# A change to a kernel

A Trainium2 kernel in Tile. Each change is traced through the code before it is run; then its result is given, and at the end why.

## The inputs

The reference program's inputs, by name, type and shape:

~~~text
L0_attn_x: float32 [8, 512, 128]
L0_attn_W_q: float32 [128, 128]
L0_attn_b_q: float32 [128]
L0_attn_W_k: float32 [128, 128]
L0_attn_b_k: float32 [128]
L0_attn_W_v: float32 [128, 128]
L0_attn_b_v: float32 [128]
L0_attn_W_o: float32 [128, 128]
L0_attn_b_o: float32 [128]
L0_attn_rel_k_table: float32 [5, 8]
L0_attn_rel_v_table: float32 [5, 8]
L0_ffn_Wqkv: float32 [6, 128, 3072]
L0_ffn_q_scale: float32 [6, 64]
L0_ffn_k_scale: float32 [6, 64]
L0_ffn_Wo: float32 [6, 1024, 128]
L0_ffn_ln_g: float32 [6, 128]
L0_ffn_ln_b: float32 [6, 128]
L0_ffn_W1: float32 [6, 128, 682]
L0_ffn_b1: float32 [6, 682]
L0_ffn_W2: float32 [6, 341, 128]
L0_ffn_b2: float32 [6, 128]
~~~

## The kernel

This version passes the check below.

~~~python
import math
from contextlib import ExitStack
import numpy as np
import concourse.bass as bass
import concourse.tile as tile
from concourse import mybir
from concourse._compat import with_exitstack
from concourse.masks import make_identity
F32 = mybir.dt.float32
F32R = mybir.dt.float32r
BF16 = mybir.dt.bfloat16
I32 = mybir.dt.int32
AF = mybir.ActivationFunctionType
ALU = mybir.AluOpType
AX = mybir.AxisListType
PSUM = bass.MemoryType.PSUM
P = 128
B, S, E = 8, 512, 128
NT = S // P
NEG = -1.0e30
AH, AD = 16, 8
VW = AH * (AD + 1) + 32 - (AD + 1)
INV = 1.0 / math.sqrt(AD)
PSA = (2, 3, 2)
GROUPS = (((0, 1, 2, 3),), ((0, 1), (2, 3)), ((0,), (1,), (2,), (3,)), ((0,), (1,), (2,), (3,)))
RING = 5
LAG = 4
READY = 13
ENG = dict(ou="A", qs="P", ks="P", mask="P", p6=9)
EARLY = ((6 * 44, 8, 9), (8 * 44 + 9, 2, 9))
DEPTH = 6
H, D = 16, 64
INNER = H * D
W = 32
ORDERS = (
    "p0 p1 v0 f s0 w2 + p2 f p3 q0 f f q1 s1 w2 k0 v1 w1 a0 r a1 w1 k1 v2 v3",
    "p0 s0 w2 p1 p2 v0 q0 f p3 f + f q1 s1 w2 k0 v1 w1 a0 r a1 w1 k1 v2 v3 f",
    "p0 p1 s0 w2 v0 v1 f p2 q0 q1 p3 s1 w2 k0 w1 + a0 r a1 w1 k1 v2 v3",
    "p0 p1 s0 w2 v0 f p2 q0 + q1 p3 v1 s1 w2 k0 w1 a0 r a1 w1 k1 v2 v3",
)
AHEAD = {17 - t: ("table", (t,)) for t in range(NT)}
AHEAD |= {28 - 3 * c: ("projection", (c,)) for c in range(4)}
PSB = (2, 6)
VAR = {'Z': '', 'N': '', 'C': '0', 'D': 0, 'hl': 'P', 'xl': 'P', 'fl': 'P', 'v': 'AAAA', 'q': 'AA', 'k': 'AA', 'pr': 'P', 'R5': 0, 'lo2': 'V'}
NW = P // W
QK_SCALE = 8.0
DFF = int(E * 4 * 2 / 3)
FCH = [(c, min(P, DFF - c)) for c in range(0, DFF, P)]
LN_EPS = 1e-5
LATE = ((slice(0, E // 2), 0), (slice(E // 2, E), 1))
RSQRT = float(0x5F3759DF)
def rsqrt(nc, y, x, t, s=None):
    v = nc.vector
    v.tensor_scalar(y.bitcast(I32), x.bitcast(I32), -0.5, RSQRT, ALU.mult, ALU.add)
    v.tensor_mul(t, x, y)
    v.tensor_mul(t, t, y)
    if s is None:
        v.scalar_tensor_tensor(t, t, -10 / 3, t, ALU.add, ALU.mult)
    else:
        v.tensor_scalar_add(s, t, -10 / 3)
        v.tensor_mul(t, t, s)
    v.scalar_tensor_tensor(y, t, 5.0, y, ALU.add, ALU.mult)
    v.tensor_mul(t, x, y)
    v.scalar_tensor_tensor(t, t, -0.5 * (3 / 8) ** 3, y, ALU.mult, ALU.mult)
    v.scalar_tensor_tensor(y, t, 1.5 * (3 / 8), y, ALU.add, ALU.mult)
@with_exitstack
def kernel_body(ctx: ExitStack, tc: tile.TileContext, i: dict, out: bass.AP):
    nc = tc.nc
    const = ctx.enter_context(tc.tile_pool(name="const", bufs=1))
    state = ctx.enter_context(tc.tile_pool(name="state", bufs=1))
    ident = const.tile([P, P], F32, name="ident")
    make_identity(nc, ident)
    ident_b = const.tile([P, P], BF16, name="ident_b")
    nc.vector.tensor_copy(ident_b, ident)
    xt = state.tile([P, B, S + 1], F32, name="xt")
    nc.vector.memset(xt[:, :, 0:1], 0.0)
    spare = {}
    layers = local_layers(tc, i, ident, ident_b, xt, out, spare)
    rel_attention(tc, i, ident, ident_b, xt, out, layers, spare)
    for _ in layers:
        pass
@with_exitstack
def rel_attention(ctx: ExitStack, tc, i, ident, ident_b, xt, out, layers, spare):
    nc = tc.nc
    next(layers)
    cp = ctx.enter_context(tc.tile_pool(name="a_const", bufs=1))
    p2 = ctx.enter_context(tc.tile_pool(name="a_p2", bufs=2))
    p6 = ctx.enter_context(tc.tile_pool(name="a_p6", bufs=ENG["p6"]))
    p9 = ctx.enter_context(tc.tile_pool(name="a_p9", bufs=9))
    ps_e = ctx.enter_context(tc.tile_pool(name="a_e", bufs=PSA[1], space=PSUM))
    ps_t = ctx.enter_context(tc.tile_pool(name="a_t", bufs=PSA[2], space=PSUM))
    ps_o = ctx.enter_context(tc.tile_pool(name="a_o", bufs=1, space=PSUM))
    spare["pool"] = ps_t
    before = ExitStack()
    bp = before.enter_context(tc.tile_pool(name="a_before", bufs=2, side="right"))
    ps_s = before.enter_context(tc.tile_pool(name="a_s", bufs=PSA[0], space=PSUM, side="right"))
    work = {}
    def rows(x, b):
        return x[b].rearrange("(t p) e -> p t e", p=P)
    def fetch(b):
        x = bp.tile([P, NT, E], F32, name="a_x", bufs=1)
        nc.sync.dma_start(out=x, in_=rows(i["x"], b))
        work[b] = {"x": x, "own": [], "v": [], "kv": [], "q": [], "p": {}}
    def fetch_again(b):
        x = work[b]["x"] = p2.tile([P, NT, E], F32, name="a_res", bufs=1)
        nc.sync.dma_start(out=x, in_=rows(i["x"], b))
        nc.gpsimd.tensor_add(x, x, bias["o"].unsqueeze(1).to_broadcast([P, NT, E]))
    fetch(0)
    weights = cp.tile([P, 4 * E], F32, name="a_weights")
    nc.scalar.dma_start(out=weights, in_=i["a_weights"])
    wqkv, wo = weights[:, : 3 * E], weights[:, 3 * E :]
    given = p2.tile([P, 4 * E + 6 * AD], F32, name="a_biases", tag="a_held", bufs=1)
    nc.sync.dma_start(out=given, in_=i["a_biases"].partition_broadcast(P))
    bias = {n: given[:, k * E : (k + 1) * E] for k, n in enumerate("qkvo")}
    for k, n in enumerate(("k0", "k1", "k2", "v0", "v1", "v2")):
        bias[n] = bp.tile([P, E], F32, name=f"a_bias_{n}", bufs=1)
        nc.gpsimd.tensor_add(
            bias[n].rearrange("p (h d) -> p h d", d=AD),
            bias[n[0]].rearrange("p (h d) -> p h d", d=AD),
            given[:, 4 * E + k * AD : 4 * E + (k + 1) * AD]
            .unsqueeze(1)
            .to_broadcast([P, AH, AD]),
        )
    masks = p2.tile([P, 2 * (P + 1) + 1], F32, name="a_masks", tag="a_res", bufs=1)
    nc.scalar.dma_start(out=masks, in_=i["a_masks"])
    mask_b = bp.tile([P, P + 1], BF16, name="a_mask_b", bufs=1)
    nc.gpsimd.tensor_copy(mask_b, masks[:, : P + 1])
    mask = bp.tile([P, S], F32, name="a_mask", bufs=1)
    nc.gpsimd.memset(mask, 0.0)
    nc.gpsimd.tensor_copy(mask[:, S - P - 1 :], masks[:, : P + 1])
    first = cp.tile([P, 1], F32, name="a_first")
    nc.gpsimd.tensor_copy(first, masks[:, 2 * (P + 1) :])
    kept = [n % RING for n in range(B * NT - 2, B * NT)]
    qz = [
        (cp if n in kept else bp).tile([P, 4, 4, P], F32R, name=f"a_qz{n}", bufs=1)
        for n in range(RING)
    ]
    kTs = [
        (cp if n == (B - 1) % 2 else bp).tile([P, 4, S], F32R, name=f"a_kT{n}", bufs=1)
        for n in range(2)
    ]
    qs, ks = [], []
    for n in range(2):
        t = bp.tile([P, AH, 32], F32, name=f"a_qs{n}", bufs=1)
        nc.gpsimd.memset(t[:, :, 3 * AD :], 0.0)
        qs.append(t)
    for n in range(2):
        t = bp.tile([P, AH, 32], F32, name=f"a_ks{n}", bufs=1)
        nc.gpsimd.memset(t[:, :, 3 * AD :], 0.0)
        nc.gpsimd.memset(t[:, :, 3 * AD : 3 * AD + 2], 1.0)
        ks.append(t)
    vs = [cp.tile([P, NT, VW], F32, name=f"a_v{n}") for n in range(2)]
    for n in "qo":
        kept = cp.tile([P, E], F32, name=f"a_bias_{n}")
        nc.gpsimd.tensor_copy(kept, bias[n])
        bias[n] = kept
    xT = bp.tile([P, S + 1], F32, name="a_xT", bufs=1)
    nc.gpsimd.memset(xT[:, 0:1], 0.0)
    zero = bp.tile([P, 1], F32, name="a_zero", bufs=1)
    nc.gpsimd.memset(zero, 0.0)
    def clear(n):
        for g in range(4):
            rows_of_g = qz[n][:, g].rearrange("p j q -> p (j q)")
            if n:
                nc.scalar.copy(rows_of_g, zero.to_broadcast([P, S]))
            else:
                nc.vector.memset(rows_of_g.bitcast(F32), 0.0)
    def clear_values():
        for v in vs:
            nc.gpsimd.memset(v, 0.0)
            nc.gpsimd.memset(v[:, :, AD : AH * (AD + 1) : AD + 1], 1.0)
    def of_head(v, t):
        return v[:, t, : AH * (AD + 1)].rearrange("p (h d) -> p h d", d=AD + 1)[:, :, 0:AD]
    def heads(t):
        return t.rearrange("p (h d) -> p h d", d=AD)
    def wide(t):
        return t.unsqueeze(2).to_broadcast([P, AH, AD])
    def twice(t):
        return heads(t).unsqueeze(2).to_broadcast([P, AH, 2, AD])
    def turn(src):
        tr = ps_t.tile([P, 4, P], F32, name="a_turn_ps", tag="t")
        for g in range(4):
            nc.tensor.transpose(
                tr[:, g, :], src[:, 4 * g : 4 * g + 4, :].rearrange("p h r -> p (h r)"), ident
            )
        return tr
    latest = {}
    def norm(b):
        x = work[b]["x"]
        bn = bp.tile([P, NT, 6], F32, name="a_bn")
        mv = bp.tile([P, NT, 2], F32, name="a_mv")
        for t in range(NT):
            stats = nc.vector.bn_stats(bn[:, t, :], x[:, t, :])
            if t == 0 and latest:
                tc.add_manual_dep(
                    stats.ins,
                    latest["maxima"].ins.name,
                    mybir.DependencyInfo(mybir.DependencyClass.NoSync, mybir.DependencyReason.DATA),
                    reason="maxima first",
                )
            nc.vector.bn_aggr(mv[:, t, :], bn[:, t, :])
        var = bp.tile([P, NT], F32, name="a_var")
        nc.vector.tensor_scalar_add(var, mv[:, :, 1], LN_EPS)
        rstd = bp.tile([P, NT], F32, name="a_rstd")
        rsqrt(nc, rstd, var, bp.tile([P, NT], F32, name="a_rt"))
        for t in range(NT):
            nc.vector.tensor_scalar(
                x[:, t, :], x[:, t, :], mv[:, t, 0:1], rstd[:, t : t + 1], ALU.subtract, ALU.mult
            )
    def turn_x(b):
        tr = ps_t.tile([P, NT, P], F32, name="a_xn_ps", tag="t")
        for t in range(NT):
            nc.tensor.transpose(tr[:, t, :], work[b]["x"][:, t, :], ident)
        nc.scalar.copy(xT[:, 1 : S + 1], tr.rearrange("p t q -> p (t q)"))
        for r, c in LATE:
            nc.scalar.copy(xt[r, b, c : c + S], tr[r])
    def project(b, t):
        w = work[b]
        ps = ps_t.tile([P, 3, E], F32, name="a_tok_ps", tag="t")
        nc.tensor.matmul(
            ps.rearrange("p a e -> p (a e)"),
            lhsT=xT[:, 1 + t * P : 1 + (t + 1) * P],
            rhs=wqkv,
            start=True,
            stop=True,
        )
        ps1 = ps_t.tile([P, 2, E], F32, name="a_tok1_ps", tag="t")
        nc.tensor.matmul(
            ps1.rearrange("p a e -> p (a e)"),
            lhsT=xT[:, t * P : (t + 1) * P],
            rhs=wqkv[:, E:],
            start=True,
            stop=True,
        )
        q = bp.tile([P, E], F32, name="a_q")
        nc.vector.tensor_add(q, ps[:, 0, :], bias["q"])
        k0 = bp.tile([P, E], F32, name="a_k0", bufs=1)
        nc.vector.tensor_add(k0, ps[:, 1, :], bias["k0"])
        kv = bp.tile([P, 2, E], F32, name="a_kv", bufs=4)
        nc.scalar.copy(kv, ps[:, 1:3, :])
        kv1 = bp.tile([P, 2, E], F32, name="a_kv1", bufs=4)
        nc.scalar.copy(kv1, ps1)
        w["kv"].append((kv, kv1))
        qr, kr = qs[t % 2], ks[t % 2]
        hi = qr[:, :, 0 : 2 * AD].rearrange("p h (a d) -> p h a d", a=2)
        nc.scalar.copy(hi.bitcast(F32R), twice(q))
        (nc.gpsimd if ENG["qs"]=="P" else nc.vector).tensor_sub(qr[:, :, 2 * AD : 3 * AD].bitcast(F32R), heads(q), qr[:, :, 0:AD])
        hi = kr[:, :, 0 : 4 * AD].rearrange("p h (a d) -> p h a d", a=4)[:, :, 0:3:2, :]
        nc.scalar.copy(hi.bitcast(F32R), twice(k0))
        (nc.gpsimd if ENG["ks"]=="P" else nc.vector).tensor_sub(kr[:, :, AD : 2 * AD].bitcast(F32R), heads(k0), kr[:, :, 0:AD])
        w["q"].append(q)
    def own(b, t):
        w = work[b]
        q, (kv, kv1) = w["q"][t], w["kv"][t]
        k1 = bp.tile([P, E], F32, name="a_k1", tag="a_k1", bufs=1)
        k2 = bp.tile([P, E], F32, name="a_k2", bufs=1)
        nc.gpsimd.tensor_add(k1, kv1[:, 0, :], bias["k1"])
        nc.gpsimd.tensor_add(k2, kv[:, 0, :], bias["k2"])
        s = p9.tile([P, 3, AH], F32, name="a_s", bufs=12)
        nc.gpsimd.tensor_mul(k1, k1, q)
        nc.gpsimd.tensor_mul(k2, k2, q)
        nc.vector.tensor_reduce(s[:, 1, :], heads(k1), AX.X, ALU.add)
        nc.vector.tensor_reduce(s[:, 2, :], heads(k2), AX.X, ALU.add)
        if t == 0:
            nc.vector.tensor_scalar_add(s[:, 1, :], s[:, 1, :], first)
        w["own"].append(s)
    def rows_of(b, t):
        return qz[(NT * b + t) % RING]
    def turn_q(b, t):
        q = bp.tile([P, 4, P], F32, name="a_qT", bufs=1)
        nc.scalar.copy(q.bitcast(F32R), turn(qs[t % 2]))
        for j in range(4):
            r = slice(32 * j, 32 * j + 32)
            nc.sync.dma_start(
                out=rows_of(b, t)[r, :, j, :].bitcast(F32), in_=q[r]
            )
    def turn_k(b, t):
        w = work[b]
        if t == 0:
            w["kT"] = kTs[b % 2]
        nc.scalar.copy(w["kT"][:, :, t * P : (t + 1) * P], turn(ks[t % 2]))
    def maxima(b, t, g):
        w = work[b]
        s = w["own"][t]
        n = (t + 1) * P
        m = {1: 4, 2: 2, 3: 1, 4: 1}[t + 1]
        first_key = max(t * P - 1, 0)
        width = n - first_key
        for j in range(0, 4, m):
            sc = ps_s.tile([P, S], F32, name="a_sc_ps")
            sc = sc[:, : m * n].rearrange("p (a k) -> p a k", a=m)
            if m > 1:
                nc.tensor.matmul(
                    sc[:, :, first_key:],
                    lhsT=ident_b,
                    rhs=mask_b[:, P + 1 - width :].unsqueeze(1).to_broadcast([P, m, width]),
                    start=True,
                    stop=False,
                    skip_group_check=True,
                )
            for a in range(m):
                nc.tensor.matmul(
                    sc[:, a, :],
                    lhsT=rows_of(b, t)[:, g, j + a, :],
                    rhs=w["kT"][:, g, :n],
                    start=m == 1,
                    stop=a == m - 1,
                    skip_group_check=True,
                )
            h = 4 * g + j
            if m > 1:
                latest["maxima"] = nc.vector.reduce_max(s[:, 0, h : h + m], sc, axis=AX.X)
            else:
                latest["maxima"] = nc.vector.tensor_tensor_reduce(
                    out=sc[:, 0, :],
                    in0=sc[:, 0, :],
                    in1=mask[:, S - n :],
                    scale=1.0,
                    scalar=-3.0e38,
                    op0=ALU.add,
                    op1=ALU.max,
                    accum_out=s[:, 0, h : h + 1],
                )
            yield
    def take_off(b, t):
        w = work[b]
        s = w["own"][t]
        nm = bp.tile([P, AH], F32, name="a_nm")
        nc.vector.tensor_reduce(
            nm, s.rearrange("p a h -> p h a"), AX.X, ALU.max, negate=True
        )
        parts = w["parts"] = bp.tile([P, 4, 2, 4], F32, name="a_parts")
        hi, lo = (parts[:, :, n, :].rearrange("p j g -> p g j") for n in range(2))
        of = nm.rearrange("p (g j) -> p g j", j=4)
        nc.vector.tensor_copy(hi.bitcast(F32R), of)
        nc.vector.tensor_sub(lo.bitcast(F32R), of, hi)
        s = s[:, 1:3, :]
        nc.gpsimd.tensor_add(s, s, nm.unsqueeze(1).to_broadcast([P, 2, AH]))
        nc.scalar.activation(s, s, AF.Exp, scale=INV)
    def turn_maxima(b, t):
        tr = ps_t.tile([32, P], F32, name="a_nm_ps", tag="t")
        nc.tensor.transpose(tr, work[b]["parts"].rearrange("p j r g -> p (j r g)"), ident)
        nmT = bp.tile([32, P], F32, name="a_nmT")
        nc.scalar.copy(nmT.bitcast(F32R), tr)
        for j in range(4):
            r = 32 * j + 3 * AD
            nc.sync.dma_start(
                out=rows_of(b, t)[r : r + 2, :, j, :].bitcast(F32),
                in_=nmT[8 * j : 8 * j + 8, :],
            )
    def value(b, t):
        w = work[b]
        kv, kv1 = w["kv"][t]
        nc.gpsimd.tensor_add(of_head(vs[b % 2], t), heads(kv[:, 1, :]), heads(bias["v0"]))
        v = p9.tile([P, E], F32, name="a_vo")
        v1 = bp.tile([P, E], F32, name="a_v1", tag="a_k1", bufs=1)
        s = w["own"][t]
        nc.gpsimd.tensor_add(v, kv1[:, 1, :], bias["v1"])
        nc.gpsimd.tensor_add(v1, kv[:, 1, :], bias["v2"])
        nc.gpsimd.tensor_mul(heads(v), heads(v), wide(s[:, 1, :]))
        nc.gpsimd.tensor_mul(heads(v1), heads(v1), wide(s[:, 2, :]))
        nc.gpsimd.tensor_add(v, v, v1)
        nc.gpsimd.tensor_add(s[:, 0, :], s[:, 1, :], s[:, 2, :])
        w["v"].append(v)
    def exponentials(b, t, g, c):
        w = work[b]
        ps = ps_e.tile([P, 4, P], F32, name="a_st_ps")
        nc.tensor.matmul(
            ps.rearrange("p j q -> p (j q)"),
            lhsT=w["kT"][:, g, c * P : (c + 1) * P],
            rhs=rows_of(b, t)[:, g].rearrange("p j q -> p (j q)"),
            start=True,
            stop=True,
        )
        pr = w["p"][t, g, c] = p6.tile([P, 4, P], F32, name="a_p")
        nc.scalar.activation(pr, ps, AF.Exp, scale=INV)
        n = {t: P, t - 1: 1}.get(c, 0)
        if n:
            nc.gpsimd.affine_select(
                out=pr[:, :, :n],
                in_=pr[:, :, :n],
                pattern=[[0, 4], [1, n]],
                compare_op=ALU.is_ge,
                fill=0.0,
                base=(t - c) * P - 2,
                channel_multiplier=-1,
            )
    def product(b, t, groups):
        w = work[b]
        if groups[0] == 0:
            w["o"] = ps_o.tile([P, 4, P], F32, name="a_o_ps")
        o = w["o"]
        for g in groups:
            for c in range(t + 1):
                pr = w["p"].pop((t, g, c))
                for j in range(4):
                    h = (4 * g + j) * (AD + 1)
                    nc.tensor.matmul(
                        o[32 * j : 32 * j + 32, g, :],
                        lhsT=vs[b % 2][:, c, h : h + 32],
                        rhs=pr[:, j, :],
                        start=c == 0,
                        stop=c == t,
                        skip_group_check=True,
                    )
        if groups[-1] == 3:
            w["sum"] = p2.tile([P, 4, P], F32, name="a_ou")
            nc.scalar.copy(w["sum"], o)
    def join(b, t):
        w = work[b]
        s, v = w["own"][t], w["v"][t]
        tr = ps_t.tile([P, 4, P], F32, name="a_ou_ps", tag="t")
        for g in range(4):
            nc.tensor.transpose(tr[:, g, :], w["sum"][:, g, :], ident)
        got = tr.rearrange("p g (h d) -> p (g h) d", d=32)
        rs = p2.tile([P, AH], F32, name="a_rs")
        nc.vector.tensor_add(rs, got[:, :, AD], s[:, 0, :])
        nc.vector.reciprocal(rs, rs)
        nc.vector.tensor_add(heads(v), got[:, :, 0:AD], heads(v))
        nc.gpsimd.tensor_mul(heads(v), heads(v), wide(rs))
    def turn_joined(b):
        w = work[b]
        tr = ps_t.tile([P, NT, P], F32, name="a_oT_ps", tag="t")
        for t in range(NT):
            nc.tensor.transpose(tr[:, t, :], w["v"][t], ident)
        w["oT"] = p2.tile([P, NT, P], F32, name="a_oT", tag="a_held", bufs=1)
        nc.scalar.copy(w["oT"], tr)
    def give(b):
        w = work.pop(b)
        y = ps_t.tile([P, NT, E], F32, name="a_y_ps", tag="t")
        for t in range(NT):
            nc.tensor.matmul(y[:, t, :], lhsT=w["oT"][:, t, :], rhs=wo, start=True, stop=True)
        x = w["x"]
        nc.vector.tensor_add(x, x, y)
        nc.sync.dma_start(out=rows(out, b), in_=x)
    units = 44
    starts = (0, 4, 12, 28, units)
    due, exps = {}, {}
    def at(u, step, *args):
        due.setdefault(u, []).append((step, args))
    e = 0
    for b in range(B):
        u = units * b
        if b:
            at(u - 40, fetch, b)
        at(u - 34, norm, b)
        at(u - 23, turn_x, b)
        for t in range(NT):
            v = u + starts[t]
            at(v - 19, project, b, t)
            at(v - 13, own, b, t)
            at(v - 12, turn_q, b, t)
            at(v - 9, turn_k, b, t)
            v = u + starts[t + 1]
            at(v - 1, take_off, b, t)
            at(v + 6, turn_maxima, b, t)
            at(v + 7, value, b, t)
            e = max(e, v + READY)
            for groups in GROUPS[t]:
                for g in groups:
                    for c in range(t + 1):
                        exps[e] = b, t, g, c
                        e += 1
                at(e - 1 + LAG, product, b, t, groups)
            at(e + 5, join, b, t)
            if t == 2:
                at(e, fetch_again, b)
        at(e + 8, turn_joined, b)
        at(e + 12, give, b)
    at(units * B + 8, before.close)
    for start, step, count in EARLY:
        for n in range(count):
            at(start + step * n, next, layers)
    for n, u in enumerate((-19, -15, -7, 0, 5)):
        at(u, clear, n)
    at(-8, clear_values)
    def maxima_of(b):
        for t in range(NT):
            for g in range(4):
                yield from maxima(b, t, g)
    maxs = iter(())
    with tc.manual_schedule(engines={nc.tensor.engine}):
        for u in range(min(due), max(due) + 1):
            if u in exps:
                exponentials(*exps[u])
            todo = due.get(u, [])
            for step, args in todo:
                if step is product:
                    step(*args)
            b, k = divmod(u, units)
            if k == 0 and 0 <= b < B:
                maxs = maxima_of(b)
            next(maxs, None)
            for step, args in todo:
                if step is not product:
                    step(*args)
def local_layers(tc, i, ident, ident_b, xt, out, spare):
    with ExitStack() as ctx:
        yield from steps_of_layers(ctx, tc, i, ident, ident_b, xt, out, spare)
def steps_of_layers(ctx, tc, i, ident, ident_b, xt, out, spare):
    nc = tc.nc
    def pool(name, bufs, **kw):
        return ctx.enter_context(tc.tile_pool(name=name, bufs=bufs, reuse_waits="tile", **kw))
    wp = pool("b_w", 2, side="right")
    w1p = pool("b_w1", 1, side="right")
    w3p = pool("b_w3", 3, side="right")
    last = {}
    def eng(c):
        return nc.gpsimd if c == "P" else nc.vector
    def ecopy(c):
        return nc.scalar.copy if c == "A" else nc.vector.tensor_copy
    def in_turn(step):
        ins = step.ins
        if "any" in last:
            tc.add_manual_dep(
                ins,
                last["any"].name,
                mybir.DependencyInfo(mybir.DependencyClass.NoSync, mybir.DependencyReason.DATA),
                reason="one table at a time",
            )
        last["any"] = ins
    def split(hi, lo, x, lo_engine=None):
        nc.scalar.copy(hi, x)
        (lo_engine or nc.vector).tensor_sub(lo, x, hi.bitcast(F32))
    def root_tile(n):
        x = spare["pool"].tile([P, 2, n], F32, name="root_ps", tag=spare.get("tag", "t"))
        return x[:, 0], x[:, 1]
    def product(ps, lhs, rhs):
        (ah, al), (bh, bl) = lhs, rhs
        nc.tensor.matmul(ps, lhsT=ah, rhs=bh, start=True, stop=False)
        nc.tensor.matmul(ps, lhsT=ah, rhs=bl, start=False, stop=False)
        nc.tensor.matmul(ps, lhsT=al, rhs=bh, start=False, stop=True)
    def load(l):
        w = {}
        w["1"] = [p2.tile([P, 2 * DFF], F32R, name=f"w1_{k}", bufs=1) for k in ("hi", "lo")]
        for c in range(0, 2 * DFF, DFF):
            raw = wp.tile([P, DFF], F32, name="w1", tag="raw", bufs=2)
            nc.sync.dma_start(out=raw, in_=i["W1"][l, :, c : c + DFF])
            split(*(x[:, c : c + DFF] for x in w["1"]), raw)
        if VAR["D"]:
            raw = wp.tile([P, len(FCH), E], F32, name="w2", tag="raw", bufs=2)
        else:
            raw = w["2f"] = p2.tile([P, len(FCH), E], F32, name="w2", bufs=1)
        if VAR["D"]: w["2"] = [p2.tile([P, len(FCH), E], F32R, name=f"w2_{k}", bufs=1) for k in ("hi", "lo")]
        for n, (c, m) in enumerate(FCH):
            nc.sync.dma_start(out=raw[:m, n, :], in_=i["W2"][l, c : c + m, :])
        for n, (c, m) in enumerate(FCH if VAR["D"] else ()):
            split(*(x[:m, n] for x in w["2"]), raw[:m, n])
        w["g"] = p2.tile([P, 3], F32, name="wg")
        for n, k in enumerate(("ln_g", "ln_b", "b2")):
            nc.sync.dma_start(out=w["g"][:, n : n + 1], in_=i[k][l].unsqueeze(1))
        w["b1"] = p2.tile([P, 2, len(FCH)], F32, name="wb1")
        for a in range(2):
            for n, (c, m) in enumerate(FCH):
                nc.sync.dma_start(
                    out=w["b1"][:m, a, n : n + 1],
                    in_=i["b1"][l, a * DFF + c : a * DFF + c + m].unsqueeze(1),
                )
        return w
    def load_scales(l):
        sc = by_turns[l % 2].tile([P, 4, D], F32, name="wsc")
        nc.sync.dma_start(
            out=sc.rearrange("p a d -> p (a d)"), in_=i["scales"][l].partition_broadcast(P)
        )
        return sc
    def load_table(l, t):
        if t == 0:
            scales[l] = load_scales(l)
        rot = by_turns[l % 2].tile([P, 4, D], F32, name=f"wrot{t}")
        nc.sync.dma_start(out=rot, in_=i["trig"][:, :, t])
        nc.gpsimd.tensor_mul(rot, rot, scales[l])
        tables[l, t] = rot
    def load_projection(l, c):
        raw = wp.tile([P, 512], F32, name="wqk_raw", tag="raw", bufs=2)
        nc.sync.dma_start(out=raw, in_=i["Wqk"][l, c])
        hi = by_turns[l % 2].tile([P, 512], F32R, name=f"wqk_hi{c}")
        lo = by_turns[l % 2].tile([P, 512], F32R, name=f"wqk_lo{c}")
        split(hi, lo, raw)
        projections.setdefault((l, c // 2), []).append((hi, lo))
    def load_values(l):
        joint[l] = []
        for m in range(2):
            wv = wp.tile([P, 2, 2, P], F32, name="wv_raw", tag="raw", bufs=2)
            nc.sync.dma_start(out=wv, in_=i["WvT"][l, m])
            wo = wp.tile([P, 2, 2, E], F32, name="wo_raw", tag="raw", bufs=2)
            nc.sync.dma_start(out=wo, in_=i["Wo"][l, m])
            if l == 0:
                yield
            hi = w3p.tile([P, 2, 4, E], F32R, name="wvo_hi")
            lo = w3p.tile([P, 2, 4, E], F32R, name="wvo_lo")
            joint[l] += [
                [x[:, j].rearrange("p g e -> p (g e)") for x in (hi, lo)] for j in range(2)
            ]
            banks = [
                spare["pool"].tile([P, 2, 2, P], F32, name="wvo_ps", tag=spare.get("tag", "t"))
                for _ in range(2)
            ]
            for j in range(2):
                for g in range(2):
                    for p, ps in enumerate(banks):
                        r = slice(D * p, D * p + D)
                        nc.tensor.matmul(
                            ps[:, j, g, :],
                            lhsT=wv[r, j, g, :],
                            rhs=wo[r, j, g, :],
                            start=True,
                            stop=True,
                        )
            for p, ps in enumerate(banks):
                split(hi[:, :, 2 * p : 2 * p + 2, :], lo[:, :, 2 * p : 2 * p + 2, :], ps)
            yield
            yield
    def shifted(b):
        hi = pq.tile([P, S], F32R, name="xs_hi")
        lo = pq.tile([P, S], F32R, name="xs_lo")
        split(hi, lo, xt[:, b, 0:S], eng(VAR["xl"]))
        return hi, lo
    def halves(xs, t):
        return [x[:, t * P : (t + 1) * P] for x in xs]
    def project(n, c):
        part, a = divmod(c, 2)
        l, b, t = tiles[n]
        if c == 0:
            ready[n] = {"ss": pq.tile([P, 2, H], F32, name="ss")}
        if a == 0:
            ready[n][part] = [
                pq.tile([P, H, 2, D // 2], F32, name="q", bufs=4),
                pq.tile([P, H, 2, D // 2], F32, name="rot", bufs=2),
                pq.tile([P, 2, H, D // 2], F32, name="sq"),
            ]
        q, v, sq = ready[n][part]
        xs, w, ss = streams[l, b], projections[l, part], ready[n]["ss"]
        cos, sin = (
            tables[l, t][:, 2 * part + m, :].rearrange("p (a d) -> p a d", a=2) for m in range(2)
        )
        def wide(x):
            return x.unsqueeze(1).to_broadcast([P, H, D // 2])
        ps = spare["qk"].tile([P, H, D // 2], F32, name="qk_ps", tag=spare.get("tag", "qk"))
        product(ps.rearrange("p h d -> p (h d)"), halves(xs, t), w[a])
        nc.vector.tensor_mul(q[:, :, a], ps, wide(cos[:, a, :]))
        nc.vector.tensor_mul(v[:, :, 1 - a], ps, wide(sin[:, 1 - a, :]))
        nc.scalar.activation(sq[:, a], ps, AF.Square)
        if a == 0:
            return
        adds = nc.vector if n < 2 else nc.gpsimd
        adds.tensor_add(q, q, v)
        if str(part) in VAR["C"]:
            nc.gpsimd.tensor_add(sq[:, 0], sq[:, 0], sq[:, 1])
            nc.vector.tensor_reduce(ss[:, part, :], sq[:, 0], AX.X, ALU.add)
        else:
            nc.vector.tensor_reduce(
                ss[:, part, :], sq.rearrange("p a h d -> p h a d"), AX.XY, ALU.add
            )
        ready[n][part] = q.rearrange("p h a d -> p h (a d)")
    def normalise(n):
        ss = ready[n]["ss"]
        x, t = root_tile(2 * H)
        r = pq.tile([P, 2, H], F32, name="rn")
        nc.vector.tensor_scalar_max(x, ss.rearrange("p m h -> p (m h)"), 1e-24)
        rsqrt(nc, r.rearrange("p m h -> p (m h)"), x, t, pq.tile([P, 2 * H], F32, name="rn_s"))
        for m in range(2):
            q = ready[n][m]
            scales_by = nc.vector if n < 2 else nc.gpsimd
            scales_by.tensor_mul(q, q, r[:, m, :].unsqueeze(2).to_broadcast([P, H, D]))
    def turn_q(n, c):
        if c == 0:
            turned[n] = {"q": p2.tile([P, H // 2, P], F32, name="qT")}
        turn(ready[n][0], c, turned[n]["q"], "q")
    def turn_k(n, c):
        t = tiles[n][2]
        turned[n]["k"] = keys[:, :, t * P : W + (t + 1) * P]
        turn(ready[n][1], c, turned[n]["k"][:, :, W : W + P], "k")
        if c == 1:
            del ready[n]
    def turn(q, c, dst, what):
        tr = ps_x.tile([P, 4, P], F32, name="qkT_ps", tag="x")
        for m in range(4):
            hp = 4 * c + m
            nc.tensor.transpose(
                tr[:, m, :], q[:, 2 * hp : 2 * hp + 2, :].rearrange("p h d -> p (h d)"), ident
            )
        ecopy(VAR[what][c])(dst[:, 4 * c : 4 * c + 4, :], tr)
    def scores(n, g):
        t = tiles[n][2]
        if g == 0:
            probs[n] = {
                "pr": p2.tile([P, 2, 2, NW, 2 * W], F32, name="pr", bufs=1),
                "mx": p2.tile([P, 2, 2, NW], F32, name="mx"),
                "sm": p2.tile([P, 2 * 2 * NW], F32, name="sm"),
            }
        pr, mx, sm = (probs[n][k] for k in ("pr", "mx", "sm"))
        qT, kT = turned[n]["q"], turned[n]["k"]
        mask = masks[:, 0 if t == 0 else 1].rearrange("p w k -> p (w k)")
        banks = [ps_sc.tile([P, NW, 2 * W], F32, name="sc_ps") for _ in range(2)]
        for ps in banks:
            nc.tensor.matmul(
                ps.rearrange("p w k -> p (w k)"),
                lhsT=ident_b,
                rhs=mask,
                start=True,
                stop=False,
                skip_group_check=True,
            )
        for w in range(NW):
            for j in range(4):
                for p, ps in enumerate(banks):
                    r = slice(D * p, D * p + D)
                    nc.tensor.matmul(
                        ps[32 * j : 32 * j + 32, w, :],
                        lhsT=qT[r, 4 * g + j, W * w : W * w + W],
                        rhs=kT[r, 4 * g + j, W * w : W * w + 2 * W],
                        start=False,
                        stop=w == NW - 1,
                        skip_group_check=True,
                    )
        for p, ps in enumerate(banks):
            nc.vector.tensor_reduce(mx[:, p, g], ps, AX.X, ALU.max, negate=True)
            for w in range(NW):
                m = (2 * p + g) * NW + w
                in_turn(
                    nc.scalar.activation(
                        pr[:, p, g, w, :],
                        ps[:, w, :],
                        AF.Exp,
                        bias=mx[:, p, g, w : w + 1],
                        accum_out=sm[:, m : m + 1],
                    ),
                )
        if g == 0:
            return
        del turned[n]
        flat = pr.rearrange("p a g w k -> p (a g w) k")
        nc.vector.reciprocal(sm, sm)
        eng(VAR["pr"]).tensor_mul(flat, flat, sm.unsqueeze(2).to_broadcast([P, 16, 2 * W]))
        pT = p2.tile([P, 2, 2, NW, 2, W], F32, name="pT", bufs=1)
        nc.vector.transpose(
            pT.rearrange("p a g w b q -> p (a g w b q)"), pr.rearrange("p a g w k -> p (a g w k)")
        )
        probs[n] = pT
    def values(n, j):
        l, b, t = tiles[n]
        if j == 0:
            valued[n] = [vp.tile([P, 2, 2, E], F32, name="vw") for _ in range(NW)]
        ps = ps_x.tile([P, 512], F32, name="v_ps", tag="x")
        product(ps, halves(streams[l, b], t), joint[l][j])
        v = p3.tile([P, 512], F32, name="v")
        ecopy(VAR['v'][j])(v, ps)
        for w in range(NW):
            nc.sync.dma_start(
                out=valued[n][w][32 * j : 32 * j + 32].rearrange("p a g e -> p (a g e)"),
                in_=v[W * w : W * w + W, :],
            )
    def attend(n, p):
        t, pT = tiles[n][2], probs[n]
        if p == 0:
            attended[n] = ps_x.tile([P, E], F32, name="y_ps", tag="x")
        y = attended[n]
        keys = [valued[n - 1][-1] if t else None, *valued[n]]
        for g in range(2):
            for half in range(2):
                for w in range(NW):
                    v = keys[w + half]
                    if v is None:
                        continue
                    nc.tensor.matmul(
                        y[W * w : W * w + W, :],
                        lhsT=pT[:, p, g, w, half, :],
                        rhs=v[:, p, g, :],
                        start=(p, g, half) == (0, 0, 0 if keys[w] is not None else 1),
                        stop=(p, g, half) == (1, 1, 1),
                    )
        if p == 0:
            return
        del probs[n]
        ys = p2.tile([P, E], F32, name="ys")
        nc.scalar.copy(ys, y)
        attended[n] = ys
    def add(n):
        l, b, t = tiles[n]
        yT = ps_x.tile([P, P], F32, name="yT_ps", tag="x")
        nc.tensor.transpose(yT, attended.pop(n), ident)
        for r, c in LATE:
            at = xt[r, b, c + t * P : c + (t + 1) * P]
            nc.vector.tensor_add(at, at, yT[r])
    def feed_forward(l, b, w):
        if l == DEPTH - 1:
            res = wp.tile([P, NT, E], F32, name="res", tag="raw", bufs=2)
            nc.sync.dma_start(out=res, in_=token_rows(b))
        xs = p1.tile([P, S], F32, name="fx")
        hi = p1.tile([P, S], F32R, name="fx_hi")
        lo = p1.tile([P, S], F32R, name="fx_lo", tag="fx_lo")
        split(hi, lo, xt[:, b, 0:S], eng(VAR["fl"]))
        yield
        mean = ps_x.tile([P, S], F32, name="mean_ps", tag="x")
        nc.tensor.matmul(mean, lhsT=ones, rhs=hi, start=True, stop=False)
        nc.tensor.matmul(mean, lhsT=ones, rhs=lo, start=False, stop=True)
        nc.vector.scalar_tensor_tensor(xs, mean, -1.0 / E, xt[:, b, 0:S], ALU.mult, ALU.add)
        sq = p1.tile([P, S], F32, name="fsq", tag="fx_lo")
        nc.scalar.activation(sq, xs, AF.Square)
        yield
        var = ps_x.tile([P, NT], F32, name="var_ps", tag="x")
        for t in range(NT):
            nc.tensor.matmul(
                var[:, t : t + 1],
                lhsT=sq[:, t * P : (t + 1) * P],
                rhs=mean_w[:, 0:1],
                start=True,
                stop=True,
            )
        ve, vt = root_tile(NT)
        nc.vector.tensor_scalar_add(ve, var, LN_EPS)
        rstd = p1.tile([P, NT], F32, name="rstd")
        rsqrt(nc, rstd, ve, vt, p1.tile([P, NT], F32, name="rstd_s"))
        parts = [p1.tile([P, NT], F32R, name=f"rstd_{n}") for n in ("hi", "lo")]
        nc.vector.tensor_copy(parts[0], rstd)
        nc.vector.tensor_sub(parts[1], rstd, parts[0].bitcast(F32))
        yield
        dg = [p3.tile([P, NT, P], F32R, name="dg", tag="h", bufs=3) for _ in range(2)]
        for n in range(2):
            nc.gpsimd.tensor_mul(
                dg[n],
                ident.unsqueeze(1).to_broadcast([P, NT, P]),
                parts[n].bitcast(F32).unsqueeze(2).to_broadcast([P, NT, P]),
            )
        wide = ps_x.tile([P, S], F32, name="rstd_ps", tag="x")
        for n in range(2):
            nc.tensor.matmul(
                wide,
                lhsT=ones,
                rhs=dg[n].rearrange("p t q -> p (t q)"),
                start=n == 0,
                stop=n == 1,
            )
        gain, bias = w["g"][:, 0:1], w["g"][:, 1:2]
        nc.vector.scalar_tensor_tensor(xs, xs, gain, wide, ALU.mult, ALU.mult)
        hi = p1.tile([P, S], F32R, name="fx_hi")
        lo = p1.tile([P, S], F32R, name="fx_lo", tag="fx_lo")
        nc.scalar.activation(hi, xs, AF.Identity, bias=bias)
        nc.vector.scalar_tensor_tensor(lo, xs, bias, hi.bitcast(F32), ALU.add, ALU.subtract)
        yield
        gates = []
        for n, (c, m) in enumerate(FCH):
            gate = ps_x.tile([P, S], F32, name="gate_ps", tag="x")
            product(gate[:m], [x[:, DFF + c : DFF + c + m] for x in w["1"]], (hi, lo))
            gates.append(gate)
        hidden = []
        for n, (c, m) in enumerate(FCH):
            h = p3.tile([P, S], F32, name="h", bufs=3)
            in_turn(
                nc.scalar.activation(
                    h[:m], gates[n][:m], AF.Gelu, bias=w["b1"][:m, 1, n : n + 1]
                ),
            )
            hidden.append(h)
        for n, (c, m) in enumerate(FCH):
            yield
            h = hidden[n]
            val = ps_x.tile([P, S], F32, name="val_ps", tag="x")
            product(val[:m], [x[:, c : c + m] for x in w["1"]], (hi, lo))
            nc.vector.scalar_tensor_tensor(
                h[:m], val[:m], w["b1"][:m, 0, n : n + 1], h[:m], ALU.add, ALU.mult
            )
            if not VAR["D"]:
                continue
            hh = p1.tile([P, S], F32R, name="hh", tag=("fx", "fsq", "fx_hi")[n])
            hl = p3.tile([P, S], F32R, name="hl", tag="h", bufs=4)
            split(hh[:m], hl[:m], h[:m], eng(VAR["hl"]))
            hidden[n] = (hh, hl)
        yield
        y = ps_x.tile([P, S], F32, name="f_ps", tag="x")
        for n, (c, m) in enumerate(() if VAR["D"] else FCH):
            nc.tensor.matmul(y, lhsT=w["2f"][:m, n, :], rhs=hidden[n][:m], start=n == 0, stop=n == len(FCH) - 1)
        for n, (c, m) in enumerate(FCH if VAR["D"] else ()):
            for k, (x, z) in enumerate(((0, 0), (0, 1), (1, 0))):
                nc.tensor.matmul(
                    y,
                    lhsT=w["2"][x][:m, n, :],
                    rhs=hidden[n][z][:m],
                    start=(n == 0 and k == 0),
                    stop=(n == len(FCH) - 1 and k == 2),
                )
        for r, c in LATE:
            at = xt[r, b, c : c + S]
            nc.vector.scalar_tensor_tensor(at, y[r], w["g"][r, 2:3], at, ALU.add, ALU.add)
        if l == DEPTH - 1:
            yield
            finish(b, res)
    def token_rows(b):
        return out[b].rearrange("(t p) e -> p t e", p=P)
    def finish(b, res):
        for r, c in LATE:
            tr = ps_x.tile([P, NT, E // 2], F32, name="fin_ps", tag="x")
            for t in range(NT):
                nc.tensor.transpose(
                    tr[:, t], xt[r, b, c + t * P : c + (t + 1) * P], ident[r, r]
                )
            nc.vector.tensor_add(res[:, :, r], res[:, :, r], tr)
        nc.sync.dma_start(out=token_rows(b), in_=res)
    tiles = [(l, b, t) for l in range(DEPTH) for b in range(B) for t in range(NT)]
    weights, scales, tables, projections, joint, streams = {}, {}, {}, {}, {}, {}
    by_turns = [w1p]
    ready, turned, probs, valued, attended = {}, {}, {}, {}, {}
    feeding, making = iter(()), iter(())
    def have(n):
        return 0 <= n < len(tiles)
    yield
    yield from load_values(0)
    for t in range(NT):
        load_table(0, t)
    yield
    for c in range(4):
        load_projection(0, c)
        if c % 2:
            yield
    first = ExitStack()
    spare["qk"] = first.enter_context(
        tc.tile_pool(name="b_qk", bufs=2, reuse_waits="tile", space=PSUM, side="right")
    )
    pq = pool("b_pq", 2, side="right")
    streams[0, 0] = shifted(0)
    yield
    for n in range(2):
        for c in range(4):
            project(n, c)
            if c == 3:
                normalise(n)
            yield
    by_turns.append(pool("b_w2", 1))
    cp = pool("b_const", 1)
    p1 = pool("b_p1", 1)
    p2 = pool("b_p2", 2)
    p3 = pool("b_p3", 3)
    vp = pool("b_vw", 9)
    first.close()
    ps_sc = pool("b_sc", PSB[0], space=PSUM)
    ps_x = pool("b_x", PSB[1], space=PSUM)
    spare.update(pool=ps_x, qk=ps_x, tag="x")
    mask_f = p1.tile([P, 2, NW, 2 * W], F32, name="mask_f", tag="fx_lo")
    nc.sync.dma_start(out=mask_f, in_=i["b_mask"])
    masks = cp.tile([P, 2, NW, 2 * W], BF16, name="masks")
    nc.vector.tensor_copy(masks, mask_f)
    keys = cp.tile([P, H // 2, W + S], F32, name="kT")
    nc.vector.memset(keys[:, :, 0:W], 0.0)
    ones = cp.tile([P, P], F32R, name="ones")
    nc.vector.memset(ones.bitcast(F32), 1.0)
    mean_w = cp.tile([P, 1], F32, name="mean_w")
    nc.vector.memset(mean_w, 1.0 / E)
    fetch_of = {"table": load_table, "projection": load_projection}
    with tc.manual_schedule(engines={nc.tensor.engine}):
        for n in range(-1, len(tiles) + 2):
            more = n > -1 and have(n + 2)
            if more:
                l, b, t = tiles[n + 2]
                if t == 0:
                    streams[l, b] = shifted(b)
            if n > -1 and have(n + 3) and tiles[n + 3][1:] == (0, 0):
                making = load_values(tiles[n + 3][0])
            l, left = divmod(n, B * NT)
            left = B * NT - left
            if n > -1 and left in AHEAD and l + 1 < DEPTH:
                step, args = AHEAD[left]
                fetch_of[step](l + 1, *args)
            for step in ORDERS[n % NT].split():
                kind, k = step[0], int(step[1:] or 0)
                if kind == "p" and more:
                    project(n + 2, k)
                    l, b, t = tiles[n + 2]
                elif kind == "r" and more:
                    normalise(n + 2)
                elif kind == "q" and have(n + 1):
                    turn_q(n + 1, k)
                elif kind == "k" and have(n + 1):
                    turn_k(n + 1, k)
                elif kind == "s" and have(n):
                    scores(n, k)
                elif kind == "v" and have(n):
                    values(n, k)
                elif kind == "a" and have(n - 1):
                    attend(n - 1, k)
                elif kind == "+" and have(n - 2):
                    add(n - 2)
                    l, b, t = tiles[n - 2]
                    if t == NT - 1:
                        if l not in weights:
                            weights[l] = load(l)
                        feeding = feed_forward(l, b, weights[l])
                elif kind == "f":
                    next(feeding, None)
                elif kind == "w":
                    if have(n + k) and tiles[n + k][1:] == (0, 0):
                        next(making, None)
        for _ in feeding:
            pass
def _constants():
    f = np.float32
    half = np.arange(0, D, 2, dtype=f)
    inv_freq = (f(1.0) / f(10000.0) ** (half / f(D))).astype(f)
    pos = np.arange(S, dtype=f)
    freqs = (pos[:, None] * inv_freq[None, :]).astype(f)
    base = ((half + f(0.4 * D)) / f(1.4 * D)).astype(np.float64)
    scale = base[None, :] ** ((pos - S // 2) / (W // 2)).astype(np.float64)[:, None]
    cos, sin = np.cos(freqs.astype(np.float64)), np.sin(freqs.astype(np.float64))
    both = lambda a, b: np.concatenate([a, b], -1)
    trig = np.stack(
        [
            both(cos * scale, cos * scale) * QK_SCALE,
            both(-sin * scale, sin * scale) * QK_SCALE,
            both(cos / scale, cos / scale),
            both(-sin / scale, sin / scale),
        ]
    )
    trig = trig.reshape(4, NT, P, D).transpose(2, 0, 1, 3).astype(f)
    i = np.arange(P)[:, None, None] % W
    w = np.arange(NW)[None, :, None]
    j = np.arange(2 * W)[None, None, :] - W
    band = (j > i) | (j < i - W) | (w < 0)
    start = band | ((w == 0) & (j < 0))
    b_mask = np.where(np.stack([start, band], 1), f(NEG), f(0.0)).astype(f)
    return trig, b_mask
def kernel(**inputs):
    import concourse.bacc as _bacc
    from concourse.bass_utils import run_bass_kernel_spmd as _run
    given = {k: np.ascontiguousarray(v) for k, v in inputs.items()}
    def side(*names):
        return np.concatenate([given[f"L0_attn_{n}"] for n in names], -1)
    trig, b_mask = _constants()
    q, k = np.arange(P)[:, None], np.arange(-1, P)[None, :]
    masked = [k > q - 2, q > np.arange(P + 1)[None, :] - 2, q == 0]
    arrays = {
        "x": given["L0_attn_x"],
        "a_weights": side("W_q", "W_k", "W_v", "W_o"),
        "a_biases": np.concatenate(
            [side("b_q", "b_k", "b_v", "b_o")]
            + [given[f"L0_attn_rel_{n}_table"][:3].reshape(-1) for n in "kv"]
        ),
        "a_masks": np.where(np.concatenate(masked, 1), np.float32(NEG), np.float32(0.0)),
        "trig": np.ascontiguousarray(trig),
        "b_mask": np.ascontiguousarray(b_mask),
    }
    for n in ("ln_g", "ln_b", "W1", "b1", "W2", "b2"):
        arrays[n] = given[f"L0_ffn_{n}"]
    scales = [given[f"L0_ffn_{n}_scale"] for n in "qk"]
    arrays["scales"] = np.concatenate(
        [x for s in scales for x in (s, s[:, D // 2 :], s[:, : D // 2])], -1
    )
    wqkv = given["L0_ffn_Wqkv"]
    qk = wqkv[:, :, : 2 * INNER].reshape(DEPTH, E, 2, H, 2, D // 2)
    arrays["Wqk"] = np.ascontiguousarray(
        qk.transpose(0, 2, 4, 1, 3, 5).reshape(DEPTH, 4, E, INNER // 2)
    )
    wv = wqkv[:, :, 2 * INNER :].reshape(DEPTH, E, 2, 2, 2, 2, D)
    arrays["WvT"] = np.ascontiguousarray(
        wv.transpose(0, 3, 5, 6, 4, 2, 1).reshape(DEPTH, 2, P, 2, 2, E)
    )
    wo = given["L0_ffn_Wo"].reshape(DEPTH, 2, 2, 2, 2, D, E)
    arrays["Wo"] = np.ascontiguousarray(
        wo.transpose(0, 2, 4, 5, 3, 1, 6).reshape(DEPTH, 2, P, 2, 2, E)
    )
    nc = _bacc.Bacc("TRN2", target_bir_lowering=False, num_devices=1)
    feeds, args = {}, {}
    for n, a in arrays.items():
        feeds[f"in_{n}"] = a
        args[n] = nc.dram_tensor(
            f"in_{n}", a.shape, mybir.dt.from_np(a.dtype), kind="ExternalInput"
        ).ap()
    out = nc.dram_tensor("out_0", (B, S, E), F32, kind="ExternalOutput").ap()
    with tile.TileContext(nc, schedule_with_timeline_sim=True) as tc:
        kernel_body(tc, args, out)
    r = _run(nc, [feeds], core_ids=[0])
    return r.results[0]["out_0"]
~~~

## The check

Each version is built for the chip and then run in the instruction-level simulator with its race detector on. The run must end, and the outputs must be finite and agree with the reference within bounds. A version can fail by a data race, a semaphore race, a deadlock, NaN or inf, wrong values, a read of memory that it has not written, or a refusal by the build. The simulator fills memory that was never written with NaN and refuses most reads of bytes that still belong to an earlier tile. Tile gives a tile its slot at its first write; tiles of one tag take their slots in the order in which the code first writes them, while other ready work may be reordered; a deadlock over slots is found when the kernel is built.

## Change 1, to the kernel above

~~~diff
--- before.py
+++ after.py
@@ -109,7 +109,7 @@
     weights = cp.tile([P, 4 * E], F32, name="a_weights")
     nc.scalar.dma_start(out=weights, in_=i["a_weights"])
     wqkv, wo = weights[:, : 3 * E], weights[:, 3 * E :]
-    given = p2.tile([P, 4 * E + 6 * AD], F32, name="a_biases", tag="a_held", bufs=1)
+    given = p2.tile([P, 5 * E + 6 * AD], F32, name="a_biases", tag="a_held", bufs=1)
     nc.sync.dma_start(out=given, in_=i["a_biases"].partition_broadcast(P))
     bias = {n: given[:, k * E : (k + 1) * E] for k, n in enumerate("qkvo")}
     for k, n in enumerate(("k0", "k1", "k2", "v0", "v1", "v2")):
@@ -150,10 +150,10 @@
         nc.gpsimd.memset(t[:, :, 3 * AD : 3 * AD + 2], 1.0)
         ks.append(t)
     vs = [cp.tile([P, NT, VW], F32, name=f"a_v{n}") for n in range(2)]
-    for n in "qo":
-        kept = cp.tile([P, E], F32, name=f"a_bias_{n}")
-        nc.gpsimd.tensor_copy(kept, bias[n])
-        bias[n] = kept
+    kept = {n: cp.tile([P, E], F32, name=f"a_bias_{n}") for n in "qo"}
+    nc.gpsimd.tensor_copy(kept["q"], bias["q"])
+    nc.gpsimd.tensor_add(kept["o"], bias["o"], given[:, 4 * E + 6 * AD :])
+    bias |= kept
     xT = bp.tile([P, S + 1], F32, name="a_xT", bufs=1)
     nc.gpsimd.memset(xT[:, 0:1], 0.0)
     zero = bp.tile([P, 1], F32, name="a_zero", bufs=1)
@@ -867,6 +867,9 @@
             split(hh[:m], hl[:m], h[:m], eng(VAR["hl"]))
             hidden[n] = (hh, hl)
         yield
+        if l == DEPTH - 1:
+            finish(b, hidden, w["2f"], res)
+            return
         y = ps_x.tile([P, S], F32, name="f_ps", tag="x")
         for n, (c, m) in enumerate(() if VAR["D"] else FCH):
             nc.tensor.matmul(y, lhsT=w["2f"][:m, n, :], rhs=hidden[n][:m], start=n == 0, stop=n == len(FCH) - 1)
@@ -882,19 +885,33 @@
         for r, c in LATE:
             at = xt[r, b, c : c + S]
             nc.vector.scalar_tensor_tensor(at, y[r], w["g"][r, 2:3], at, ALU.add, ALU.add)
-        if l == DEPTH - 1:
-            yield
-            finish(b, res)
     def token_rows(b):
         return out[b].rearrange("(t p) e -> p t e", p=P)
-    def finish(b, res):
-        for r, c in LATE:
-            tr = ps_x.tile([P, NT, E // 2], F32, name="fin_ps", tag="x")
+    def finish(b, hidden, w, res):
+        y = ps_x.tile([P, NT, E], F32, name="fin_ps", tag="x")
+        for n, (c, m) in enumerate(FCH):
             for t in range(NT):
-                nc.tensor.transpose(
-                    tr[:, t], xt[r, b, c + t * P : c + (t + 1) * P], ident[r, r]
+                nc.tensor.matmul(
+                    y[:, t, :],
+                    lhsT=hidden[n][:m, t * P : (t + 1) * P],
+                    rhs=w[:m, n, :],
+                    start=n == 0,
+                    stop=n == len(FCH) - 1,
+                    skip_group_check=True,
                 )
-            nc.vector.tensor_add(res[:, :, r], res[:, :, r], tr)
+            if n == len(FCH) - 1:
+                break
+            r, c = LATE[n]
+            for t in range(NT):
+                nc.tensor.matmul(
+                    y[:, t, r],
+                    lhsT=xt[:, b, c + t * P : c + (t + 1) * P],
+                    rhs=ident[:, r],
+                    start=False,
+                    stop=False,
+                    skip_group_check=True,
+                )
+        nc.vector.tensor_add(res, res, y)
         nc.sync.dma_start(out=token_rows(b), in_=res)
     tiles = [(l, b, t) for l in range(DEPTH) for b in range(B) for t in range(NT)]
     weights, scales, tables, projections, joint, streams = {}, {}, {}, {}, {}, {}
@@ -1032,6 +1049,7 @@
         "a_biases": np.concatenate(
             [side("b_q", "b_k", "b_v", "b_o")]
             + [given[f"L0_attn_rel_{n}_table"][:3].reshape(-1) for n in "kv"]
+            + [given["L0_ffn_b2"][-1]]
         ),
         "a_masks": np.where(np.concatenate(masked, 1), np.float32(NEG), np.float32(0.0)),
         "trig": np.ascontiguousarray(trig),
~~~

### Trace

1. The hunks in order.
 - `given` widens from 4E+6AD to 5E+6AD floats in tag `a_held`.
 - `bias["q"]` is kept by a copy. `bias["o"]` is kept as a sum with `given[:, 4 * E + 6 * AD :]`. Then `bias |= kept`.
 - `feed_forward` in layer `DEPTH - 1` calls `finish(b, hidden, w["2f"], res)` and returns. The last update of `xt`, the last yield and the old `finish` go.
 - The new `finish` uses one `fin_ps` tile [P, 4, 128] F32 in tag `x`. Matmuls from `hidden`, `w`, `xt` and `ident` accumulate in it, and one add into `res` follows.
 - The host appends `L0_ffn_b2[-1]` to `a_biases`.

2. Bias width. The host array has 4·128 = 512 values, two tables of 3·8 = 24, then 128, which makes 688. The tile has 5·128 + 48 = 688. The slice from 560 is 128 wide, the same as `kept["o"]`. The table slices 512+8k to 520+8k are unmoved, so shapes and content agree. The tile grows by 512 bytes per partition, from 2240 to 2752. The other user of `a_held`, `a_oT`, needs 2048, so the slot grows by 512 bytes. That is small, and the SBUF total is not formed here.

3. Does the b2 term reach the output once? `fetch_again` adds `bias["o"]` to x, and `give` writes that x to `out`. `res` is loaded from `out` in the last layer. The last layer no longer adds `w["g"][r, 2:3]`, while layers 0 to 4 still do. The term is counted once. All calls of `fetch_again` run after `bias |= kept`, so they see the kept tiles. On GpSimd the add has two SBUF inputs and an SBUF output, which is legal.

4. Lifetimes in `finish`. `hidden[n]` for n = 0, 1, 2 are three tiles of `h` with bufs=3, written over `[:m]` rows with m = 128, 128, 85. The matmuls read `[:m]` as well. `w["2f"]` is loaded over the same rows. VAR["D"] is 0, so the names exist. `fin_ps` is 4·128·4 = 2048 bytes, exactly one bank, as large as the largest other `x` tiles. One yield fewer in the last layer only shortens the generator, and `next(feeding, None)` tolerates that.

5. Is the order of `start` flags sound in one bank? At n=0 the loop issues t=0, 1, 2, 3, each with `start=True`, to columns 0:128, 128:256, 256:384 and 384:512 of the same bank and the same four quadrants. The Trainium skill's PSUM page says `first_mm` clears the written bits of the whole 2 KiB bank over the quadrants written, leaving the data. After t=0, bits 0:128 are set. The start of t=1 clears them and sets 128:256. After t=3 only 384:512 are set.
 Next come the identity matmuls with r = 0:64, c = 0, `start=False`. For t=0 they meet clear bits in columns 0:64, so they overwrite the first chunk's product there. For t=1 and t=2 the same happens. For t=3 they accumulate.
 At n=1 the product for t=0 adds in columns 0:64 and overwrites 64:128, where bits are still clear. By n=2 every bit is set and it adds. The first chunk's 128 hidden rows are thus lost for token blocks 0, 1 and 2.

6. Could the simulator clear only the written columns and hide this? In `maxima` with t=1, m=2, the mask matmul starts on columns from `first_key` = 127 only, and the following matmuls cover all 256 keys with `start=False`. Those columns 0:127 come out right in a reused bank only when `start` clears beyond its own output. The passing code therefore depends on the bank-wide clear, and step 5 stands. `skip_group_check=True` takes away the group check on these matmuls. This gives finite wrong values.

7. Who wrote the bytes of the new `xt` reads? The removed transposes read `xt[r, ...]`, half of the partitions each. The new ones read `xt[:, b, c + t * P : c + (t + 1) * P]`, all 128.
 - n=0, c=0: columns 0:512. Partitions 64:128 have column 0 from the memset and 1:512 from `turn_x`. Partitions 0:64 have 0:512. All are written.
 - n=1, c=1, t=0: columns 1:129, written. For t=2, columns 257:385 are written too.
 - n=1, c=1, t=3: columns 385:513. On partitions 64:128, column 512 is written by `turn_x` with r = 64:128, c = 1. On partitions 0:64 every writer uses c = 0, so it stops at column 511.
 The tile is [P, B, 513], and `nc.vector.memset(xt[:, :, 0:1], 0.0)` covers column 0 only. Column 512 of partitions 0:64 has no writer in any batch.

8. Does the identity's zero remove that value? `rhs=ident[:, r]` with r = 64:128 holds zeros on rows 0:64, but the contraction still multiplies them by `xt`. The never-written column holds NaN in the simulator, and NaN · 0 is NaN. The column is the last token of block 3, so `y[127, 3, 64:128]` becomes NaN. The later n=2 product adds to it and leaves it NaN. `res` takes it, then `out[b, 511, 64:128]`. `xt` is in pool `state`, open from the start of the kernel before the large pools, so no earlier tile supplies a finite value there.

9. Ordering elsewhere: Tile tracks the reads of `xt`, `hidden` and `fin_ps`, and the closing add takes one PSUM input, `y`, with SBUF `res`. No race and no slot cycle shows in the printed lines.

10. Weighing. Two faults are certain on every schedule: the lost first-chunk sums of step 5 and the never-written column of step 7. Finite wrong sums would be met only in the final comparison. The unwritten column acts earlier, in the first `finish` at its n=1, t=3 matmul. Since such memory is filled with NaN rather than refused, the forecast is a NaN on the way to the output. A report worded as an unwritten read is the near alternative, and wrong values stand behind both.

Verdict before the run: it produces NaN or inf (chance of passing: 2 in 100).

### Result

The version read memory that it had not written, or went out of bounds.

~~~text
RuntimeError: Attempt to read data for sbuf tensor xt_68 (id: 8) accessed memory that's partially uninitialized
~~~

## Trying a fix

Step 7 found the refused read: `xt_68` is `xt`, partially uninitialized because column 512 of partitions 0:64 has no writer. A zero there suffices, since `ident` cancels it. Step 5's separate loss of sums needs a single `start` per bank.

~~~diff
--- before.py
+++ after.py
@@ -75,4 +75,5 @@
     xt = state.tile([P, B, S + 1], F32, name="xt")
     nc.vector.memset(xt[:, :, 0:1], 0.0)
+    nc.vector.memset(xt[0 : E // 2, :, S : S + 1], 0.0)
     spare = {}
     layers = local_layers(tc, i, ident, ident_b, xt, out, spare)
@@ -896,5 +897,5 @@
                     lhsT=hidden[n][:m, t * P : (t + 1) * P],
                     rhs=w[:m, n, :],
-                    start=n == 0,
+                    start=n == 0 and t == 0,
                     stop=n == len(FCH) - 1,
                     skip_group_check=True,
~~~

Every `xt` byte read at c=1, t=3 now has a finite writer, and the identity's zero rows cancel the filler. Only the first matmul clears the bank; blocks 1 to 3 overwrite clear bits, and later products add. No tile grows. The added memset precedes all other use and touches no column that another instruction writes on partitions 0:64. The remaining risk is a fault the early stop hid, such as final values out of bounds; it seems small. Chance of passing: 90 in 100.

The patched version passed the check.

The pass confirms that the patched version reads no unwritten `xt` and agrees with the reference; it was not run on a chip. The patch cures the fault and keeps the change's design, at the price of one small memset. No run tested the `start` line alone. "needs a single `start` per bank" is too strong: `give` starts four blocks in one bank, soundly, since none accumulates afterwards.

## Why change 1 failed

The rule comes from the message and the printed check: a matmul reads its whole operand, so each element needs a writer, even one that meets a zero of `ident[:, r]`. Before the change, `xt[r, b, ...]` with `ident[r, r]` read each half only with its own shift.

On a chip, finite leftovers would vanish against those zeros, but NaN or infinity bits would spoil features 64 to 127 of the last token. The harm there is therefore unclear.

For the sums, the rule is the bank-wide clear of the Trainium skill's PSUM page: no other `start` that writes any of the same 32-partition quadrants of the bank may come between the first and the last matmul of an accumulating block.

The trace in hindsight. The forecast named the right bytes but the wrong outcome: it expected NaN to travel to the output, while the simulator refused the read. Step 7 decided the case. Step 10 is false in "such memory is filled with NaN rather than refused": the message shows a refusal at the read. Step 8's path to `y[127, 3, 64:128]` is sound arithmetic but was never reached.

The loss in step 5 was never seen in a run, because the refusal came first. By the PSUM page's bank-wide clear it stands, and the patched version does not have it: only the matmul with n = 0 and t = 0 clears the bank.

To carry over. When reads of half the partitions become one full-partition read multiplied by identity zeros, check that each half has a writer at every column of the new read, above all at the first and last column of each shift; the zeros do not excuse an unwritten operand.
